# A change to a kernel

A Trainium2 kernel in raw Bass. Each change is traced through the code before it is run; then its result is given, and at the end why.

## The inputs

From the reference program:

~~~python
kernel_name = 'mk_adaln_d2_jaxref_r8_0af8b9'
~~~

The reference program's inputs, by name, type and shape:

~~~text
L0_attn_x: float32 [4, 1024, 128]
L0_attn_qkv_w: float32 [128, 384]
L0_attn_qkv_b: float32 [384]
L0_attn_out_w: float32 [128, 128]
L0_attn_out_b: float32 [128]
L0_attn_proj: float32 [16, 8, 64]
L0_ffn_Wr: float32 [128, 64]
L0_ffn_br: float32 [64]
L0_ffn_Wup: float32 [64, 128, 32]
L0_ffn_bup: float32 [64, 32]
L0_ffn_Wgate: float32 [64, 128, 32]
L0_ffn_bgate: float32 [64, 32]
L0_ffn_Wdown: float32 [64, 32, 128]
L0_ffn_bdown: float32 [64, 128]
L0_c: float32 [4, 128]
L0_wmod: float32 [128, 768]
L1_attn_W_qkv: float32 [384, 128]
L1_attn_W_out: float32 [128, 128]
L1_attn_b_out: float32 [128]
L1_ffn_w_gate: float32 [352, 128]
L1_ffn_w_up: float32 [352, 128]
L1_ffn_w_down: float32 [128, 352]
L1_c: float32 [4, 128]
L1_wmod: float32 [128, 768]
~~~

## The kernel

This version passes the check below. Parts that the changes do not touch are left out, as marked.

~~~python
from contextlib import ExitStack
import concourse.bass as bass
from concourse import mybir
F32 = mybir.dt.float32
F16 = mybir.dt.float16
BF16 = mybir.dt.bfloat16
U32 = mybir.dt.uint32
ALU = mybir.AluOpType
ACT = mybir.ActivationFunctionType
AX = mybir.AxisListType
ds = bass.ds
P = 128
NB = 4
L = 1024
T = NB * L
ST = 512
# ... lines 17 to 19 left out
E, HH = 64, 32
GS, NG = 64, T // 64
BUDGET = NG * 16
EBLK = E * HH // P
FS = 32768.0
LN_EPS = 1e-5
FIRST = 1
I_FF = 352
NBLK = [128, 128, 96]
QW = 6 * P + I_FF
class Chain:
    def __init__(self, eng, sem, turn=None, per=0, first=0):
        self.eng, self.sem, self.turn, self.per, self.n, self.first = eng, sem, turn, per, 0, first
    def __call__(self, ins):
        self.n += 1
        ins.then_inc(self.sem, 1)
        base = 0 if self.turn is None else self.turn * self.per
        self.eng.wait_ge(self.sem, base + self.first + self.n)
    def end(self):
        assert self.turn is None or self.n == self.per, self.n
def split_mm(nc, out, w_hi, w_lo, x_hi, x_lo, start=True, stop=True):
    nc.tensor.matmul(out, w_hi, x_hi, start=start, stop=False)
    nc.tensor.matmul(out, w_lo, x_hi, start=False, stop=False)
    return nc.tensor.matmul(out, w_hi, x_lo, start=False, stop=stop)
def blocks(ap):
# ... lines 45 to 67 stand in the diff
    x_t = x.rearrange("b (s p) d -> (b s) p d", p=P)
    out_t = out.rearrange("b (s p) d -> (b s) p d", p=P)
    ctx = ExitStack()
    with ctx:
        def sb(name, shape, dt=F32):
            return ctx.enter_context(nc.sbuf_tensor(name, shape, dt))
        def scoped(stage):
# ... lines 75 to 79 left out
            def clear():
                nums = sorted(h.num for h in taken)
                runs = [n for n in nums if n - 1 not in nums]
                for first in runs:
                    last = next(n for n in nums if n >= first and n + 1 not in nums)
                    nc.gpsimd.sem_clear(range(first, last + 1))
                nc.all_engine_barrier()
            def sem(name):
                taken.append(stage.enter_context(nc.semaphore(name)))
                return taken[-1]
            stage.callback(clear)
            return sem, stand
        banks = ctx.enter_context(nc.psum_tensor("bank", [P, 8, ST], F32))
        bank = [banks[:, i, :] for i in range(8)]
        XT = sb("XT", [P, T])
        Hhi, Hlo = sb("Hhi", [P, T], F16), sb("Hlo", [P, T], F16)
        ident = sb("ident", [P, P])
# ... lines 97 to 102 stand in the diff
        Wqkv = [sb(f"Wqkv{j}", [P, 3 * P], F16) for j in "hl"]
        projbd = sb("projbd", [P, NH * MF])
        bqk = sb("bqk", [P, 2])
        identb, above = sb("identb", [P, P], BF16), sb("above", [P, P], BF16)
        bv = sb("bv", [P, P])
        Wo0 = sb("Wo0", [P, P])
        causal = sb("causal", [P, P])
        Wrs = [sb(f"Wrs{j}", [P, E], F16) for j in "hl"]
        brb = sb("brb", [P, E])
        RS = sb("RS", [P, T // 2])
        keys = sb("keys", [P, T // 2])
        F2 = sb("F2", [P, T], F16)
# ... lines 115 to 125 left out
        def layer_norm_steps(tag, tmp, sem, l, j0, h32=None):
            NJ = 4
            def tb(name, dt=F32):
                return [tmp.enter_context(nc.sbuf_tensor(f"{tag}_{name}{j}", [P, ST], dt)) for j in range(NJ)]
            sq, rs, xn = tb("sq"), tb("rs"), tb("xn")
            hf = tb("hf") if h32 is None else None
            cen, var = bank[0:4], bank[4:8]
            s_cen, s_sq, s_var, s_ln, s_rs, s_xn, s_h, s_hi, s_lo = (
                sem(f"{tag}_{n}") for n in ("cen", "sq", "var", "ln", "rs", "xn", "h", "hi", "lo"))
            cols = lambda t, j: ds(t * NJ * ST + j * ST, ST)
            def on_pe(pe, t):
                for j in range(NJ):
                    pe.wait_ge(s_xn, FIRST + t * NJ)
# ... lines 139 to 145 left out
            def on_act(act, t):
# ... lines 147 to 149 left out
                for j in range(NJ):
                    act.wait_ge(s_var, FIRST + t * NJ + j + 1)
                    act.wait_ge(s_xn, FIRST + t * NJ)
# ... lines 153 to 156 left out
                for j in range(NJ):
                    b = t * 2 + j // 2
                    act.wait_ge(s_xn, FIRST + t * NJ + j + 1)
                    dst = Hhi if h32 is None else h32
                    act.nop(nofuse=True)
                    nc.scalar.activation(dst[:, cols(t, j)], xn[j][:], ACT.Identity,
                                         bias=mod[:, l, j0, ds(b, 1)],
                                         scale=mod[:, l, j0 + 1, ds(b, 1)]).then_inc(s_hi, 1)
            def on_dve(dve, t):
                for j in range(NJ):
# ... lines 167 to 169 left out
                    nc.vector.tensor_tensor(xn[j][:], cen[j][:, :], rs[j][:], ALU.mult).then_inc(s_xn, 1)
                    if h32 is None:
                        dve.wait_ge(s_xn, FIRST + t * NJ + j + 1)
                        dve.wait_ge(s_lo, FIRST + t * NJ)
                        nc.vector.tensor_scalar(hf[j][:], xn[j][:], mod[:, l, j0 + 1, ds(b, 1)],
                                                mod[:, l, j0, ds(b, 1)], ALU.mult, ALU.add).then_inc(s_h, 1)
                if h32 is None:
                    for j in range(NJ):
                        dve.wait_ge(s_hi, FIRST + t * NJ + j + 1)
                        dve.wait_ge(s_h, FIRST + t * NJ + j + 1)
                        nc.vector.tensor_tensor(Hlo[:, cols(t, j)], hf[j][:], Hhi[:, cols(t, j)],
                                                ALU.subtract).then_inc(s_lo, 1)
# ... lines 182 to 201 left out
        with ExitStack() as tmp:
            sem, _ = scoped(tmp)
            ln_sem, ln_stand = scoped(tmp)
            def tb(name, shape, dt=F32):
                return tmp.enter_context(nc.sbuf_tensor(name, shape, dt))
# ... lines 207 to 211 left out
            wr_f, bd_f = tb("wr_f", [P, E]), tb("bd_f", [P, P])
            wu_f, wg_f = tb("wu_f", [P, E * HH]), tb("wg_f", [P, E * HH])
            w1_f, wo1_f = tb("w1_f", [P, 3, P]), tb("wo1_f", [P, P])
# ... lines 215 to 220 stand in the diff
            s_mods = sem("prep_mods")
            s_load = sem("prep_load")
            s_wo = sem("prep_wo")
# ... lines 224 to 228 left out
            s_q4, s_tr = sem("prep_q4"), sem("prep_tr")
            s_dve, s_lnd = sem("prep_dve"), sem("prep_lnd")
            s_x = [sem(f"prep_x{i}") for i in range(8)]
# ... lines 232 to 238 stand in the diff
                @block.sync
                def _(sp):
                    def load(which, s, dst, src):
                        sp.dma_start(dst, src).then_inc(s, 16)
# ... lines 243 to 253 left out
                    sp.wait_ge(s_zero, 2)
# ... lines 255 to 272 left out
                    sp.wait_ge(s_wo, n_load[4])
                @block.gpsimd
                def _(pool):
# ... lines 276 to 279 left out
                    step(nc.gpsimd.memset(ident[:], 1.0))
                    step(nc.gpsimd.affine_select(out=ident[:], in_=ident[:], compare_op=ALU.is_equal, fill=0.0,
# ... lines 282 to 287 left out
                                                 base=0, pattern=[[-1, P]], channel_multiplier=1))
                    step(nc.gpsimd.memset(above[:], 0.0))
                    step(nc.gpsimd.affine_select(out=above[:], in_=above[:], compare_op=ALU.is_ge, fill=-3e38,
# ... lines 291 to 296 stand in the diff
                        v = spread[E * part:E * part + E, :, :].rearrange("p k (a c) -> p k a c", c=HH)
                        step(nc.gpsimd.affine_select(out=v, in_=v, compare_op=ALU.is_equal, fill=0.0, base=0,
                                                     pattern=[[-4, EBLK], [-1, 4], [0, HH]], channel_multiplier=1))
                    assert step.n == N_CONST
                    pool.wait_ge(s_ew, n_load[1])
                    step = Chain(pool, s_pool)
                    for (hi, lo), src in ((Wrs, wr_f), (Wu, wu_f), (bd, bd_f)):
                        step(nc.gpsimd.tensor_scalar(src[:], src[:], WS, None, ALU.mult))
                        step(nc.gpsimd.tensor_copy(hi[:], src[:]))
                        step(nc.gpsimd.tensor_tensor(lo[:], src[:], hi[:], ALU.subtract))
                    step(nc.gpsimd.tensor_scalar(bg[:], bg[:], WS, None, ALU.mult))
                @block.scalar
                def _(act):
                    for i in range(8):
                        act.dma_start(xin[:, i], x_t[4 * i:4 * i + 4].rearrange("s p d -> p s d")).then_inc(s_x[i], 16)
                    for i in range(8):
                        act.wait_ge(s_xt[i % 2], i // 2 + 1)
                        nc.scalar.copy(XT[:, i * ST:(i + 1) * ST], bank[i % 2][:, :]).then_inc(s_xtd[i % 2], 1)
# ... lines 315 to 320 left out
                def _(pe):
# ... lines 322 to 335 left out
                    pe.wait_ge(s_dve, 1)
# ... lines 337 to 345 left out
                    nc.tensor.transpose(bank[4][:, 3 * P:4 * P], wo1_f[:], ident[:]).then_inc(s_tr, 1)
# ... lines 347 to 355 left out
                def _(dve):
                    step = Chain(dve, s_dve)
                    dve.wait_ge(s_const, N_CONST)
# ... lines 359 to 379 left out
                    fp4_quant(nc, step, wq_n[:], wq_q[:], QW, work).then_inc(s_q4, 1)
# ... lines 381 to 393 left out
        SORT_LOCAL = []
# ... lines 395 to 403 left out
        def compare_exchange(dst, src, size, flip):
# ... lines 405 to 407 left out
            first, second = a[:, :, 0:m], a[:, :, m:size]
# ... lines 409 to 412 left out
        def sort_local(dve, a, stepped, base, pads, scores_in, first, last):
            own = slice(a * SORTED_RUN, (a + 1) * SORTED_RUN)
            for i in range(first, last):
# ... lines 416 to 419 left out
                src = RS[:, own] if i == 0 else pads[(i + 1) % 2][:]
                dst = keys[:, own] if i == len(SORT_LOCAL) - 1 else pads[i % 2][:]
                compare_exchange(dst, src, *SORT_LOCAL[i]).then_inc(stepped, 1)
        class Router:
            def __init__(self, tag, tmp, sem):
                def tb(name, shape):
                    return tmp.enter_context(nc.sbuf_tensor(f"{tag}_{name}", shape, F32))
# ... lines 427 to 440 left out
            def variance(self, pe, ps, u):
                pe.wait_ge(*self.done(u, "sq"))
                nc.tensor.matmul(ps, mean_w[:], self.sq[:], start=True, stop=True).then_inc(self.s["var"], 1)
# ... lines 444 to 484 left out
                nc.vector.tensor_tensor(self.xn[:], self.xn[:], self.rs[:], ALU.mult).then_inc(self.s["xn"], 1)
# ... lines 486 to 505 left out
            def divide_by_sum(self, dve, u):
                step = Chain(dve, self.s["dve"], u, 4, FIRST + 2)
                ex, rc = self.pr, self.rc
# ... lines 509 to 516 left out
        def causal_attention():
            NCH, NU = T // P, T // ST
            with ExitStack() as tmp:
                sem, stand = scoped(tmp)
                def tb(name, shape):
                    return tmp.enter_context(nc.sbuf_tensor("att_" + name, shape, F32))
# ... lines 523 to 535 left out
                psF, psX, psO, psM = bank[0:4], bank[4:6], bank[6], bank[7]
# ... lines 537 to 545 left out
                SORTS = {}
                for a, counts in enumerate(([6, 6, 6, 6, 6, 5, 5, 5], [8, 8, 8, 7, 7, 7], [12, 11, 11, 11])):
                    first = 0
# ... lines 549 to 552 left out
                MERGES = {26: (0, 5), 27: (5, 5)}
                stand()
                with nc.Block() as block:
# ... lines 556 to 561 left out
                    def _(pe):
# ... lines 563 to 642 left out
                        def by_token(t):
                            pe.wait_ge(s_["Od"], FIRST + t + 1)
                            for g in range(2):
                                m = nc.tensor.transpose(psM[:, g * P:(g + 1) * P], ob[:, g * P:(g + 1) * P], ident[:])
                            m.then_inc(s_["To"], 1)
# ... lines 648 to 720 left out
                    def _(act):
# ... lines 722 to 754 left out
                        def gated(s):
                            act.wait_ge(s_["Y"], FIRST + s + 1)
                            act.wait_ge(s_["xu"], FIRST + s)
                            nc.scalar.activation(yt[:], psM, ACT.Identity, bias=ga_bo[:, 0, s // 2:s // 2 + 1],
                                                 scale=mod[:, 0, 2, s // 2:s // 2 + 1]).then_inc(s_["yd"], 1)
# ... lines 760 to 795 left out
                    def _(dve):
# ... lines 797 to 837 left out
                        def sort(t, part):
                            if t in SORTS:
                                a, first, n = SORTS[t]
# ... lines 841 to 843 left out
                            if t in MERGES:
                                first, n = MERGES[t]
# ... lines 846 to 886 left out
        def route():
            ITEMS = T // ST * EBLK
# ... lines 889 to 891 left out
            BY_DVE = AT_SWAP + 10
            IN_ROUNDS, AHEAD = 12, 9
            NU_, NGT, NM = 9, 6, 4
            W = T // 2
            with ExitStack() as tmp:
                sem, stand = scoped(tmp)
                def tb(name, shape, dt=F32):
                    return tmp.enter_context(nc.sbuf_tensor("so_" + name, shape, dt))
# ... lines 900 to 923 left out
                psU, psG = bank[1:4], bank[4:7]
# ... lines 925 to 927 left out
                s_pc, s_dve, s_top = sem("so_pc"), sem("so_dve"), sem("so_top")
# ... lines 929 to 937 left out
                def gate_taken(eng, m):
                    if m >= BY_DVE:
                        eng.wait_ge(s_g, FIRST + m - BY_DVE + 1)
                    elif m >= 0:
                        eng.wait_ge(s_made, FIRST + m + 1)
                stand(dma=s_store)
                with nc.allow_low_precision("counts up to 2048, exact in float16"), nc.Block() as block:
# ... lines 945 to 973 left out
                    def _(act):
# ... lines 975 to 978 left out
                        for m in range(ITEMS):
# ... lines 980 to 983 left out
                            nc.scalar.activation(u[m % NU_][:], psU[m % 3][:, :], ACT.Silu, bias=bu[:, k:k + 1],
                                                 scale=1.0 / WS).then_inc(s_u, 1)
                            if n >= 0:
                                act.wait_ge(s_G, FIRST + m + 1)
                                act.wait_ge(s_u, FIRST + m + 1)
                                if n >= NGT:
# ... lines 990 to 996 stand in the diff
                        for i in range(2):
                            cols = slice(i * W // 2, (i + 1) * W // 2)
# ... lines 999 to 1001 left out
                    def _(sp):
                        def store(first, last):
                            for m in range(first, last):
                                sp.wait_ge(s_made, FIRST + m + 1)
                                sp.dma_start(hidden[:, m // EBLK, m % EBLK, :], made[m % NM][:]).then_inc(s_store[m % NM], 16)
                        store(0, AT_SWAP)
                        sp.wait_ge(s_top, FIRST + 1)
                        sp.dma_start(other[0:E, :], key[1][E:P, :]).then_inc(s_sw, 16)
                        sp.dma_start(other[E:P, :], key[1][0:E, :]).then_inc(s_sw, 16)
                        store(AT_SWAP, ITEMS)
                        for part, src, s in ((0, fhi, s_f), (1, flo, s_fl)):
                            sp.wait_ge(s, FIRST + 2)
                            for half in range(2):
                                dst = F2[E * part:E * part + E, :].rearrange("p (c a t) -> p c a t", a=2, t=P)
                                sp.dma_start(dst[:, :, half, :], src[E * half:E * half + E, :].rearrange(
                                    "p (c t) -> p c t", t=P)).then_inc(s_f2, 16)
                        sp.wait_ge(s_f2, FIRST + 64)
                        for i in range(NM):
                            sp.wait_ge(s_store[i], 16 + 16 * (ITEMS // NM))
                    @block.tensor
                    def _(pe):
                        rt.centre(pe, bank[0], LAST, 0)
                        rt.variance(pe, bank[7], 0)
                        def up_and_gate(first, last):
                            for m in range(first, last):
                                tile, k = m // EBLK, m % EBLK
                                cols, w = slice(tile * ST, tile * ST + ST), slice(k * P, k * P + P)
                                if m > 2:
                                    pe.wait_ge(s_u, FIRST + m - 2)
                                split_mm(nc, psU[m % 3][:, :], Wu[0][:, w], Wu[1][:, w], Hhi[:, cols],
                                         Hlo[:, cols]).then_inc(s_U, 1)
                                gate_taken(pe, m - 3)
                                split_mm(nc, psG[m % 3][:, :], Wg[0][:, w], Wg[1][:, w], Hhi[:, cols],
                                         Hlo[:, cols]).then_inc(s_G, 1)
# ... lines 1036 to 1038 left out
                        at = BY_DVE + AHEAD
# ... lines 1040 to 1042 left out
                        for r in range(ROUNDS):
# ... lines 1044 to 1047 left out
                            up_and_gate(at, at + n)
                            at += n
                        pe.wait_ge(s_eq, FIRST + 1)
                        nc.tensor.matmul(bank[0][:, 0:32], ones16[:], gt[:], start=True, stop=True)
                        nc.tensor.matmul(bank[0][:, 32:64], first_half[:], eq[:], start=True, stop=True)
                        nc.tensor.matmul(bank[0][:, 64:96], below[:], eq[:], start=True, stop=True)
                        nc.tensor.matmul(bank[0][:, 96:128], same_half[:], eq[:], start=True, stop=True).then_inc(s_pe, 1)
# ... lines 1055 to 1067 stand in the diff
                        rt.normalise(dve, LAST, 0)
                        rt.h_low(dve, LAST, 0)
                        rt.less_maximum(dve, bank[7], 0)
# ... lines 1071 to 1091 left out
                        cur, at = key[0], 0
                        def exchange(size, flip, cols=slice(0, W)):
                            nonlocal cur, at
                            at = 1 - at
# ... lines 1096 to 1113 left out
                        cur, at = key[0], 0
# ... lines 1115 to 1123 left out
                        for r in range(ROUNDS):
# ... lines 1125 to 1128 left out
                            nc.vector.tensor_reduce(cnt[:], cmp_[:], AX.X, ALU.add).then_inc(s_cnt, 1)
# ... lines 1130 to 1145 left out
                        nc.vector.tensor_reduce(vv[:, 0:1], gm, AX.X, ALU.min).then_inc(s_vh, 1)
# ... lines 1147 to 1152 left out
                        nc.vector.tensor_reduce(cg16[:], cg[:], AX.X, ALU.max).then_inc(s_cg, 1)
# ... lines 1154 to 1159 left out
                        nc.vector.tensor_reduce(ends[:], run[:, :, P - 1:P], AX.X, ALU.max).then_inc(s_ends, 1)
# ... lines 1161 to 1175 left out
                        for half in range(2):
                            cols = slice(half * W // 2, (half + 1) * W // 2)
                            dve.wait_ge(s_f, FIRST + half + 1)
                            nc.vector.scalar_tensor_tensor(flo[:, cols], other[:, cols], FS, fhi[:, cols], ALU.mult,
                                                           ALU.subtract).then_inc(s_fl, 1)
        def experts():
            NT, AHEAD = T // ST, 2
            with ExitStack() as tmp:
                sem, stand = scoped(tmp)
                def tb(name, n, shape=[P, ST]):
                    return [tmp.enter_context(nc.sbuf_tensor(f"ex_{name}{j}", shape, F32)) for j in range(n)]
                pg, hh = tb("pg", 4, [P, 2, ST]), tb("hh", 4)
                rec, y = tb("rec", 2), tb("y", 1)[0]
                sq, rs, xn, hf = (tb(n, 1)[0] for n in ("sq", "rs", "xn", "hf"))
                psW, psY, psD = bank[0:4], bank[4:6], bank[6]
                psC, psV = bank[7], bank[6]
                s_W, s_hh, s_dn = ([sem(f"ex_{n}{j}") for j in range(4)] for n in ("W", "hh", "dn"))
                s_pg = [sem(f"ex_pg{i}") for i in range(4)]
                s_D, s_dd, s_rec, s_y, s_x = (sem("ex_" + n) for n in ("D", "dd", "rec", "y", "x"))
                s_cen, s_sq, s_var, s_ln, s_rs, s_xn, s_h, s_hi, s_lo = (
                    sem("ex_" + n) for n in ("cen", "sq", "var", "ln", "rs", "xn", "h", "hi", "lo"))
                def upto(eng, s, n):
                    if not isinstance(n, int) or n > 0:
                        eng.wait_ge(s, FIRST + n)
# ... lines 1200 to 1206 left out
                with nc.Block() as block:
                    @block.sync
                    def _(sp):
# ... lines 1210 to 1212 left out
                        def buffer_used(t, i):
                            for k in (2 * i, 2 * i + 1):
                                sp.wait_ge(s_hh[k % 4], FIRST + t * 4 + k // 4 + 1)
# ... lines 1216 to 1332 left out
        def linear_attention():
            EPS = 1e-6
            NT, CH = T // ST, ST // P
            with ExitStack() as tmp:
                sem, stand = scoped(tmp)
                def tb(name, shape):
                    return tmp.enter_context(nc.sbuf_tensor("la_" + name, shape, F32))
# ... lines 1340 to 1344 left out
                at, atT, ot = ([tb(f"{n}{j}", [P, ST]) for j in range(2)] for n in ("at", "atT", "ot"))
# ... lines 1346 to 1348 left out
                s_nd, s_dn, s_rd, s_at, s_t, s_tc, s_o, s_ot, s_x = (
                    sem("la_" + n) for n in ("nd", "dn", "rd", "at", "t", "tc", "o", "ot", "x"))
                def upto(eng, s, n):
                    if n > 0:
                        eng.wait_ge(s, FIRST + n)
                stand()
                psQ, psKV, psA = bank[0:2], bank[2:6], bank[6]
                with nc.Block() as block:
# ... lines 1357 to 1387 left out
                    def _(act):
                        with act.Fori(0, NB) as b:
                            for c in range(NC):
# ... lines 1391 to 1393 left out
                                nc.scalar.copy(vt[i][:, 0:P], psKV[i][:, P:2 * P]).then_inc(s_v[i], 1)
# ... lines 1395 to 1411 left out
                psN, psD, psT, psO = bank[0:2], bank[2:4], bank[4:6], bank[6:8]
                with nc.Block() as block:
# ... lines 1414 to 1446 left out
                    def _(act):
                        for t in range(NT + 1):
                            if t < NT:
                                upto(act, s_t, t + 1)
                                upto(act, s_o, t - 1)
                                nc.scalar.copy(atT[t % 2][:], psT[t % 2][:, :]).then_inc(s_tc, 1)
# ... lines 1453 to 1460 left out
                    def _(dve):
                        for t in range(NT + 2):
                            if t < NT:
# ... lines 1464 to 1468 left out
                                nc.vector.reciprocal(rd[j][:], dn[j][:]).then_inc(s_rd, 1)
# ... lines 1470 to 1475 left out
                            if t > 1:
                                own = slice((t - 2) * ST, (t - 1) * ST)
                                upto(dve, s_ot, t - 1)
                                nc.vector.tensor_tensor(XT[:, own], XT[:, own], ot[t % 2][:], ALU.add).then_inc(s_x, 1)
        def fp4_network():
            CH = ST // P
            NT = T // ST
            with ExitStack() as tmp:
                sem, stand = scoped(tmp)
                def tb(name, shape, dt=F32):
                    return tmp.enter_context(nc.sbuf_tensor("ff_" + name, shape, dt))
                hs, xq, xqT = tb("hs", [P, ST]), tb("xq", [P, ST]), tb("xqT", [P, ST])
                sg = [tb(f"sg{i}", [P, I_FF]) for i in range(2)]
                hh, hq = tb("hh", [P, CH * I_FF]), tb("hq", [P, CH * I_FF])
                hqT, xo, ot = tb("hqT", [P, 3, ST]), tb("xo", [P, ST]), tb("ot", [P, CH, P])
# ... lines 1491 to 1526 stand in the diff
                        def gate_up(t, c):
                            upto(pe, s_e2, t + 1)
                            upto(pe, s_m, t * CH + c - 1)
# ... lines 1530 to 1543 stand in the diff
                            for k, n in enumerate(NBLK):
                                m = nc.tensor.matmul(psY[:, :], wdT[0:n, k, :], hqT[0:n, k, :], start=k == 0, stop=k == 2)
                            m.then_inc(s_Y, 1)
                        def out_by_token(t):
                            upto(pe, s_e4, t)
                            upto(pe, s_xo, t + 1)
                            for c in range(CH):
                                m = nc.tensor.transpose(psX[:, c * P:(c + 1) * P], xo[:, c * P:(c + 1) * P], ident[:])
                            m.then_inc(s_T4, 1)
                        def prologue():
                            by_token(0)
                            by_token(1)
                            quantised_back(0)
                            for c in range(CH):
                                gate_up(0, c)
                            by_token(2)
                            quantised_back(1)
                            gate_up(1, 0)
                            gate_up(1, 1)
                        def turn(t, follow, behind):
# ... lines 1564 to 1588 stand in the diff
                            nc.scalar.copy(xqT[:], psX[:, :]).then_inc(s_e2, 1)
                        def silu(t, c):
# ... lines 1591 to 1601 stand in the diff
                            nc.scalar.copy(ot[:].rearrange("p c d -> p (c d)"), psX[:, :]).then_inc(s_e4, 1)
                        def prologue():
                            take_h(0)
                            take_h(1)
                            take_x(0)
                            for c in range(CH):
                                silu(0, c)
                            take_h(2)
                            take_x(1)
# ... lines 1611 to 1696 stand in the diff
        experts()
        linear_attention()
        H32 = sb("H32", [P, T])
        layer_norm("ln3", 1, 3, H32)
# ... lines 1701 to 1723 left out
~~~

## The check

Each version is built for the chip and then run in the instruction-level simulator with its race detector on. The run must end, and the outputs must be finite and agree with the reference within bounds. A version can fail by a data race, a semaphore race, a deadlock, NaN or inf, wrong values, a read of memory that it has not written, or a refusal by the build. The simulator fills memory that was never written with NaN and refuses most reads of bytes that still belong to an earlier tile.

## Change 1, to the kernel above

~~~diff
--- before.py
+++ after.py
@@ -45,23 +45,34 @@
     return ap.rearrange("p (b k) -> p b k", k=16)
 def by_block(ap):
     return ap.unsqueeze(2).to_broadcast([P, ap.shape[1], 16])
-def fp4_rounding(nc, step, src, n, w):
-    sc, rc, xn, m = w["sc"][:, 0:n // 16], w["rc"][:, 0:n // 16], w["xn"][:, 0:n], w["m"][:, 0:n]
-    step(nc.vector.tensor_reduce(sc, blocks(src), AX.X, ALU.max, apply_absolute_value=True))
-    step(nc.vector.tensor_scalar(sc, sc, 1.0 / 6.0, 1e-12, ALU.mult, ALU.max))
-    step(nc.vector.reciprocal(rc, sc))
-    step(nc.vector.tensor_scalar(rc, rc, 1.0 - 2.0 ** -24, None, ALU.mult))
-    step(nc.vector.tensor_tensor(blocks(xn), blocks(src), by_block(rc), ALU.mult))
+def fp4_scales(nc, step, src, n, w):
+    sc, rc = w["sc"][:, 0:n // 16], w["rc"][:, 0:n // 16]
+    mx = w.get("mx", sc)
+    step(nc.vector.tensor_reduce(mx, blocks(src), AX.X, ALU.max, apply_absolute_value=True))
+    step(nc.vector.scalar_tensor_tensor(sc, mx, 1.0 / 6.0, w["tiny"][:, 0:n // 16], ALU.mult, ALU.max))
+    return nc.vector.reciprocal(rc, sc)
+def fp4_divide(nc, src, n, w):
+    return nc.vector.scalar_tensor_tensor(blocks(w["xn"][:, 0:n]), blocks(src), 1.0 - 2.0 ** -24,
+                                          by_block(w["rc"][:, 0:n // 16]), ALU.mult, ALU.mult)
+def fp4_normalise(nc, step, src, n, w):
+    step(fp4_scales(nc, step, src, n, w))
+    return fp4_divide(nc, src, n, w)
+NORMALISE_STEPS = 3
+def fp4_grid(nc, step, n, w):
+    xn, m = w["xn"][:, 0:n], w["m"][:, 0:n]
     step(nc.vector.tensor_scalar(m.bitcast(U32), xn.bitcast(U32), 0x7F800000, None, ALU.bitwise_and))
     step(nc.vector.tensor_scalar(m, m, 1.0, 1.5 * 2.0 ** 22, ALU.max, ALU.mult))
     return nc.vector.tensor_tensor(xn, xn, m, ALU.add)
-ROUNDING_STEPS = 7
-def fp4_quant(nc, step, src, dst, n, w):
+GRID_STEPS = 2
+def fp4_scale(nc, step, dst, n, w):
     xn = w["xn"][:, 0:n]
-    step(fp4_rounding(nc, step, src, n, w))
     step(nc.vector.tensor_tensor(xn, xn, w["m"][:, 0:n], ALU.subtract))
     return nc.vector.tensor_tensor(blocks(dst), blocks(xn), by_block(w["sc"][:, 0:n // 16]), ALU.mult)
-FP4_STEPS = ROUNDING_STEPS + 2
+SCALE_STEPS = 1
+def fp4_quant(nc, step, src, dst, n, w):
+    step(fp4_normalise(nc, step, src, n, w))
+    step(fp4_grid(nc, step, n, w))
+    return fp4_scale(nc, step, dst, n, w)
 def program(nc, x, qkv_w, qkv_b, out_w, out_b, proj, Wr, br, Wup, bup, Wgate, bgate, Wdown, bdown,
             c0, wmod0, W_qkv1, W_out1, b_out1, w_gate, w_up, w_down, c1, wmod1, out):
     hidden = nc.dram_tensor("hidden", (P, T // ST, EBLK, ST), F32, kind="Internal").ap()
@@ -97,6 +108,7 @@
         mean_w = sb("mean_w", [P, P])
         centre_w = sb("centre_w", [P, P])
         eps_ln = sb("eps_ln", [P, 1])
+        tiny = sb("tiny", [P, ST // P * I_FF // 16])
         mod = sb("mod", [P, 2, 6, NB])
         ga_bo = sb("ga_bo", [P, 2, NB])
         gb_tile = sb("gb_tile", [P, NB, L // ST])
@@ -215,6 +227,7 @@
             wq_n, wq_q = tb("wq_n", [P, QW]), tb("wq_q", [P, QW])
             work = {k: tb("prep_" + k, [P, QW]) for k in ("xn", "m")}
             work |= {k: tb("prep_" + k, [P, QW // 16]) for k in ("sc", "rc")}
+            work["tiny"] = tiny
             xin = tb("xin", [P, 8, 4, P])
             s_zero = sem("prep_zero")
             s_const = sem("prep_const")
@@ -232,7 +245,7 @@
             s_xt = [sem(f"prep_xt{i}") for i in range(2)]
             s_xtd = [sem(f"prep_xtd{i}") for i in range(2)]
             n_load = [0, 0, 0, 0, 0]
-            N_CONST = 14
+            N_CONST = 15
             ln_pe, ln_act, ln_dve = layer_norm_steps("ln0", tmp, ln_sem, 0, 0)
             ln_stand()
             with nc.allow_non_contiguous_dma("small transposed weights"), nc.Block() as block:
@@ -291,6 +304,7 @@
                                                  base=0, pattern=[[1, P]], channel_multiplier=-1))
                     step(nc.gpsimd.memset(mean_w[:], 1.0 / P))
                     step(nc.gpsimd.memset(eps_ln[:], LN_EPS))
+                    step(nc.gpsimd.memset(tiny[:], 1e-12))
                     step(nc.gpsimd.memset(ones16[:], 1.0))
                     step(nc.gpsimd.memset(spread[:], 1.0))
                     for part in range(2):
@@ -990,7 +1004,7 @@
                                     act.wait_ge(s_made, FIRST + m - NGT + 1)
                                 nc.scalar.activation(g[n % NGT][:], psG[m % 3][:, :], ACT.Identity,
                                                      bias=bg[:, k:k + 1]).then_inc(s_g, 1)
-                            if n == 24:
+                            if n == 20:
                                 act.wait_ge(s_vh, FIRST + 1)
                                 act.dma_start(vv[0:E, 1:2], vv[E:P, 0:1]).then_inc(s_vo, 16)
                                 act.dma_start(vv[E:P, 1:2], vv[0:E, 0:1]).then_inc(s_vo, 16)
@@ -1055,13 +1069,13 @@
                         up_and_gate(at, at + 1)
                         pe.wait_ge(s_sel, FIRST + 1)
                         nc.tensor.matmul(bank[0][:, 128:160], same_e[:], sel[:], start=True, stop=True).then_inc(s_ne, 1)
-                        up_and_gate(at + 1, at + 4)
+                        up_and_gate(at + 1, at + 7)
                         pe.wait_ge(s_cg, FIRST + 1)
                         nc.tensor.matmul(bank[0][:, 160:161], same_e[:], cg16[:], start=True, stop=True).then_inc(s_cgt, 1)
-                        up_and_gate(at + 4, at + 7)
+                        up_and_gate(at + 7, at + 9)
                         pe.wait_ge(s_ends, FIRST + 1)
                         nc.tensor.matmul(bank[0][:, 176:192], swap[:], ends[:], start=True, stop=True).then_inc(s_ofs, 1)
-                        up_and_gate(at + 7, ITEMS)
+                        up_and_gate(at + 9, ITEMS)
                     @block.vector
                     def _(dve):
                         rt.take_centred(dve, bank[0], 0)
@@ -1491,36 +1505,37 @@
                 work_x = {k: tb(k, [P, ST]) for k in ("xn", "m")}
                 work_x |= {k: tb(k, [P, ST // 16]) for k in ("sc", "rc")}
                 work_h = {k: tb(k + "_h", [P, CH * I_FF]) for k in ("xn", "m")}
-                work_h |= {k: tb(k + "_h", [P, CH * I_FF // 16]) for k in ("sc", "rc")}
+                work_h["rc"] = tb("rc_h", [P, CH * I_FF // 16])
+                work_x["tiny"] = work_h["tiny"] = tiny
+                sc_h = [tb(f"sc_h{i}", [P, CH * I_FF // 16]) for i in range(2)]
+                work_h = [work_h | {"sc": sc_h[i]} for i in range(2)]
                 psH, psX, psT, psY = bank[0], bank[1], bank[6], bank[7]
                 psG, psU = (bank[2], bank[4]), (bank[3], bank[5])
+                mx_x, mx_h = {"mx": psX[:, 0:ST // 16]}, {"mx": psU[0][:, 0:CH * I_FF // 16]}
                 s_hs, s_T1, s_xq, s_T2, s_e2, s_GU, s_sg, s_m, s_T3, s_e3, s_hq, s_Y, s_xo, s_T4, s_e4, s_out, s_dve = (
                     sem("ff_" + n) for n in ("hs", "T1", "xq", "T2", "e2", "GU", "sg", "m", "T3", "e3", "hq", "Y", "xo",
                                              "T4", "e4", "out", "dve"))
-                s_round, s_grid = sem("ff_round"), sem("ff_grid")
+                s_xn, s_hn, s_round, s_grid = (sem("ff_" + n) for n in ("xn", "hn", "round", "grid"))
                 def upto(eng, s, n):
                     if not isinstance(n, int) or n > 0:
                         eng.wait_ge(s, FIRST + n)
-                def turns(eng, prologue, turn):
+                def turns(prologue, turn):
                     prologue()
-                    turn(0, 3, False)
-                    with eng.Fori(0, NT - 4) as r:
-                        turn(r + 1, 3, True)
-                    for t in range(NT - 3, NT):
-                        turn(t, NT - 1 - t, True)
+                    for t in range(NT):
+                        turn(t, NT - 1 - t, t > 0)
                 stand(dma=(s_out,))
                 with nc.Block() as block:
                     @block.tensor
                     def _(pe):
                         def by_token(t):
                             upto(pe, s_hs, t + 1)
-                            upto(pe, s_xq, t)
+                            upto(pe, s_xn, t)
                             for c in range(CH):
                                 m = nc.tensor.transpose(psH[:, c * P:(c + 1) * P], hs[:, c * P:(c + 1) * P], ident[:])
                             m.then_inc(s_T1, 1)
                         def quantised_back(t):
                             upto(pe, s_xq, t + 1)
-                            upto(pe, s_e4, t - 3)
+                            upto(pe, s_e4, t - 2)
                             for c in range(CH):
                                 m = nc.tensor.transpose(psX[:, c * P:(c + 1) * P], xq[:, c * P:(c + 1) * P], ident[:])
                             m.then_inc(s_T2, 1)
@@ -1530,14 +1545,15 @@
                             x_c = xqT[:, c * P:(c + 1) * P]
                             nc.tensor.matmul(psG[c % 2][:, 0:I_FF], x_c, wgT[:], start=True, stop=True)
                             nc.tensor.matmul(psU[c % 2][:, 0:I_FF], x_c, wuT[:], start=True, stop=True).then_inc(s_GU, 1)
-                        def hidden_back(t):
+                        def hidden_back(t, k, ps):
+                            n = NBLK[k]
                             upto(pe, s_hq, t + 1)
-                            for k, n in enumerate(NBLK):
+                            if ps is psT:
                                 upto(pe, s_e3, t * 3 + k)
-                                for c in range(CH):
-                                    at = c * I_FF + k * P
-                                    m = nc.tensor.transpose(psT[0:n, c * P:(c + 1) * P], hq[:, at:at + n], ident[:])
-                                m.then_inc(s_T3, 1)
+                            for c in range(CH):
+                                at = c * I_FF + k * P
+                                m = nc.tensor.transpose(ps[0:n, c * P:(c + 1) * P], hq[:, at:at + n], ident[:])
+                            m.then_inc(s_T3, 1)
                         def down(t):
                             upto(pe, s_e3, t * 3 + 3)
                             upto(pe, s_xo, t)
@@ -1564,25 +1580,27 @@
                             if follow > 0:
                                 gate_up(t + 1, 2)
                                 gate_up(t + 1, 3)
+                            if follow > 2:
+                                by_token(t + 3)
+                            if behind:
+                                out_by_token(t - 1)
+                            hidden_back(t, 0, psT)
                             if follow > 1:
                                 quantised_back(t + 2)
-                            if follow > 2:
-                                by_token(t + 3)
-                            hidden_back(t)
+                            hidden_back(t, 1, psT if follow > 0 else psH)
                             if follow > 1:
                                 gate_up(t + 2, 0)
+                            hidden_back(t, 2, psT if follow > 0 else psU[0])
+                            if follow > 1:
                                 gate_up(t + 2, 1)
                             down(t)
-                            if behind:
-                                out_by_token(t - 1)
-                        turns(pe, prologue, turn)
+                        turns(prologue, turn)
                         out_by_token(NT - 1)
                     @block.scalar
                     def _(act):
                         def take_h(t):
                             upto(act, s_T1, t)
-                            act.nop(nofuse=True)
-                            nc.scalar.copy(hs[:], H32[:, ds(t * ST, ST)]).then_inc(s_hs, 1)
+                            nc.scalar.copy(hs[:], H32[:, t * ST:(t + 1) * ST]).then_inc(s_hs, 1)
                         def take_x(t):
                             upto(act, s_T2, t + 1)
                             upto(act, s_GU, t * CH)
@@ -1591,11 +1609,11 @@
                             upto(act, s_GU, t * CH + c + 1)
                             upto(act, s_m, t * CH + c - 1)
                             nc.scalar.activation(sg[c % 2][:], psG[c % 2][:, 0:I_FF], ACT.Silu).then_inc(s_sg, 1)
-                        def take_hidden(t):
+                        def take_hidden(t, k, ps):
+                            n = NBLK[k]
                             upto(act, s_Y, t)
-                            for k, n in enumerate(NBLK):
-                                upto(act, s_T3, t * 3 + k + 1)
-                                nc.scalar.copy(hqT[0:n, k, :], psT[0:n, :]).then_inc(s_e3, 1)
+                            upto(act, s_T3, t * 3 + k + 1)
+                            nc.scalar.copy(hqT[0:n, k, :], ps[0:n, :]).then_inc(s_e3, 1)
                         def take_out(t):
                             upto(act, s_T4, t + 1)
                             act.wait_ge(s_out, 16 + t * 16)
@@ -1611,86 +1629,103 @@
                             silu(1, 0)
                             silu(1, 1)
                         def turn(t, follow, behind):
+                            if follow > 2:
+                                take_h(t + 3)
                             if follow > 0:
                                 silu(t + 1, 2)
                                 silu(t + 1, 3)
-                            if follow > 2:
-                                take_h(t + 3)
+                            if behind:
+                                take_out(t - 1)
+                            take_hidden(t, 0, psT)
                             if follow > 1:
                                 take_x(t + 2)
-                            take_hidden(t)
+                            take_hidden(t, 1, psT if follow > 0 else psH)
                             if follow > 1:
                                 silu(t + 2, 0)
+                            take_hidden(t, 2, psT if follow > 0 else psU[0])
+                            if follow > 1:
                                 silu(t + 2, 1)
-                            if behind:
-                                take_out(t - 1)
-                        turns(act, prologue, turn)
+                        turns(prologue, turn)
                         take_out(NT - 1)
                     @block.vector
                     def _(dve):
                         step = Chain(dve, s_dve, first=FIRST)
                         gate = gb_tile[:].rearrange("p b j -> p (b j)")
+                        def normalise_x(t):
+                            upto(dve, s_T1, t + 1)
+                            if t > 1:
+                                upto(dve, s_e2, t)
+                                upto(dve, s_e4, t - 3)
+                            fp4_normalise(nc, step, psH[:, :], ST, work_x | (mx_x if t > 1 else {})).then_inc(s_xn, 1)
                         def quantise_x(t):
-                            upto(dve, s_T1, t + 1)
+                            upto(dve, s_xn, t + 1)
+                            step(fp4_grid(nc, step, ST, work_x))
                             upto(dve, s_T2, t)
-                            fp4_quant(nc, step, psH[:, :], xq[:], ST, work_x).then_inc(s_xq, 1)
+                            fp4_scale(nc, step, xq[:], ST, work_x).then_inc(s_xq, 1)
                             upto(dve, s_xq, t + 1)
                         def gated(t, c):
                             upto(dve, s_sg, t * CH + c + 1)
                             nc.vector.tensor_tensor(hh[:, c * I_FF:(c + 1) * I_FF], sg[c % 2][:],
                                                     psU[c % 2][:, 0:I_FF], ALU.mult).then_inc(s_m, 1)
+                        def hidden_scales(t):
+                            upto(dve, s_m, t * CH + CH)
+                            step(fp4_scales(nc, step, hh[:], CH * I_FF, work_h[t % 2] | (mx_h if t > 0 else {})))
                         def quantise_hidden(t):
-                            upto(dve, s_m, t * CH + CH)
                             upto(dve, s_hq, t)
-                            fp4_rounding(nc, step, hh[:], CH * I_FF, work_h).then_inc(s_round, 1)
+                            fp4_divide(nc, hh[:], CH * I_FF, work_h[t % 2]).then_inc(s_hn, 1)
+                            upto(dve, s_hn, t + 1)
+                            fp4_grid(nc, step, CH * I_FF, work_h[t % 2]).then_inc(s_round, 1)
+                        def scale_hidden(t):
+                            upto(dve, s_round, t + 1)
+                            upto(dve, s_T3, t * 3)
+                            fp4_scale(nc, step, hq[:], CH * I_FF, work_h[t % 2]).then_inc(s_hq, 1)
                         def add_x(t):
                             upto(dve, s_Y, t + 1)
                             upto(dve, s_T4, t)
-                            nc.vector.scalar_tensor_tensor(xo[:], psY[:, :], gate[:, ds(t, 1)], XT[:, ds(t * ST, ST)],
+                            nc.vector.scalar_tensor_tensor(xo[:], psY[:, :], gate[:, t:t + 1], XT[:, t * ST:(t + 1) * ST],
                                                            ALU.mult, ALU.add).then_inc(s_xo, 1)
                         def prologue():
-                            quantise_x(0)
-                            quantise_x(1)
+                            for t in range(2):
+                                normalise_x(t)
+                                quantise_x(t)
                             for c in range(CH):
                                 gated(0, c)
-                        def turn(t, ahead1, ahead2, behind):
+                            hidden_scales(0)
+                        def turn(t, follow, behind):
                             quantise_hidden(t)
-                            if ahead1:
+                            if follow == 0:
+                                scale_hidden(t)
+                            if follow > 0:
                                 gated(t + 1, 0)
                                 gated(t + 1, 1)
-                            if ahead2:
-                                quantise_x(t + 2)
+                            if follow > 1:
+                                normalise_x(t + 2)
+                            if follow > 0:
+                                gated(t + 1, 2)
                             if behind:
                                 add_x(t - 1)
-                            if ahead1:
-                                gated(t + 1, 2)
+                            if follow > 0:
                                 gated(t + 1, 3)
-                        prologue()
-                        turn(0, True, True, False)
-                        before = step.n
-                        with dve.Fori(0, NT - 3) as r:
-                            step = Chain(dve, s_dve, r, ROUNDING_STEPS + FP4_STEPS, FIRST + before)
-                            turn(r + 1, True, True, True)
-                            step.end()
-                        step = Chain(dve, s_dve, first=FIRST + before + (NT - 3) * (ROUNDING_STEPS + FP4_STEPS))
-                        turn(NT - 2, True, False, True)
-                        turn(NT - 1, False, False, True)
+                                hidden_scales(t + 1)
+                            if follow > 1:
+                                quantise_x(t + 2)
+                        turns(prologue, turn)
                         add_x(NT - 1)
                     @block.gpsimd
                     def _(pool):
-                        with pool.Fori(0, NT) as t:
-                            xn, n = work_h["xn"], CH * I_FF
+                        for t in range(NT - 1):
+                            w, n = work_h[t % 2], CH * I_FF
                             pool.wait_ge(s_round, FIRST + t + 1)
-                            nc.gpsimd.tensor_tensor(xn[:], xn[:], work_h["m"][:], ALU.subtract).then_inc(s_grid, 1)
+                            nc.gpsimd.tensor_tensor(w["xn"][:], w["xn"][:], w["m"][:], ALU.subtract).then_inc(s_grid, 1)
                             pool.wait_ge(s_grid, FIRST + t + 1)
-                            pool.wait_ge(s_T3, FIRST + t * 3)
-                            nc.gpsimd.tensor_tensor(blocks(hq[:]), blocks(xn[:]), by_block(work_h["sc"][:]),
+                            upto(pool, s_T3, t * 3)
+                            nc.gpsimd.tensor_tensor(blocks(hq[:]), blocks(w["xn"][:]), by_block(w["sc"][:]),
                                                     ALU.mult).then_inc(s_hq, 1)
                     @block.sync
                     def _(sp):
-                        with sp.Fori(0, NT) as t:
+                        for t in range(NT):
                             sp.wait_ge(s_e4, FIRST + t + 1)
-                            sp.dma_start(out_t[ds(t * CH, CH)].rearrange("c p d -> p c d"), ot[:]).then_inc(s_out, 16)
+                            sp.dma_start(out_t[t * CH:(t + 1) * CH].rearrange("c p d -> p c d"), ot[:]).then_inc(s_out, 16)
                         sp.wait_ge(s_out, 16 + NT * 16)
         causal_attention()
         route()
~~~

### Trace

1. The hunks, in order.
 - fp4 helpers: three-instruction scales, a fused divide, and separate grid and scale parts; an optional `mx` scratch, and a new operand `tiny`.
 - Persistent `tiny` [128, 88] float32; `work["tiny"]`; `N_CONST` 14 to 15; one more memset on gpsimd.
 - `route`: vv DMAs move from `n == 24` to `n == 20`; PE splits move from at+4, at+7 to at+7, at+9.
 - `fp4_network`: loops unrolled; `sc_h` doubled; `mx` in psX (bank 1) and psU[0] (bank 3); new semaphores `s_xn`, `s_hn`; PE, ACT and DVE turns reordered; last-turn transposes go to psT, psH and psU[0].

2. New operands. `scalar_tensor_tensor(sc, mx, 1.0 / 6.0, tiny...)` follows the argument order already used by `add_x`. With `mx` in PSUM, `tiny` is in SBUF; in the divide, psH is PSUM and rc is SBUF. The Trainium skill's PSUM page permits a VectorE instruction at most one PSUM tensor input, so both are legal. The `mx` writes are float32, a 4-byte dtype, as PSUM writes require. SBUF input pairs all start at partition 0.
 Widths: tiny has 4*352//16 = 88 columns; prep needs 1120/16 = 70, x needs 32, hidden needs 88.

3. Is `tiny` written before its first read? The memset is one extra `step` before `assert step.n == N_CONST`, so the count rises by one to 15. DVE does `dve.wait_ge(s_const, N_CONST)` before `fp4_quant`. Any hidden wait on a middle count of `s_const` is left out. Prep's chain in `fp4_quant` falls from 9 steps to 8: reduce, scale, reciprocal, divide, and, max, add, subtract. The printed consumer waits on `s_q4`, or on `s_dve` at 1, which precedes the quantiser's steps or is met by any first step as before.

4. Arithmetic. The factor 1 - 2^-24 moves from rc to src. On float32 it lowers any normal value by one unit in the last place in either location, so the product differs only at the last bits. Only a value almost on a rounding tie could change its code. Zero blocks still have the 1e-12 floor. Closed as far as the bounds are known.

5. `route`: can ACT, parked at `n == 20`, starve the producer of `s_vh`? Taking the printed names, `at` starts at BY_DVE + 9; if the rounds issue IN_ROUNDS = 12, PE has issued through BY_DVE + 20 before it waits on `s_eq`. Item m needs ACT's items m-3, so this far PE needs n up to 17. Item `at` (+21) needs n = 18. Thus ACT reaches n = 20 and PE reaches even the `s_sel` matmul without ACT passing n = 20.
 The longer run `up_and_gate(at + 1, at + 7)` needs n = 24, but DVE writes `vv` with `s_vh` before the `cg16` reduce that signals `s_cg`, so `s_vh` cannot need the `cgt` matmul behind that run. ACT then proceeds. AT_SWAP and the lines computing the per-round n are left out, so at+9 against ITEMS = 128 is not checkable.

6. `fp4_network`, psH. NT = 8. `by_token(t)` now waits `s_xn` at t. The reduce is stepped, and the divide, psH's last reader, increments `s_xn`. So bank 0 is free. The normalised xn stays in work_x from `normalise_x(t+2)` to `quantise_x(t+2)`; between them only hidden buffers, hh and xo are written by DVE. xq is protected by `upto(dve, s_T2, t)` before `fp4_scale`.

7. psX now has DVE, PE and ACT users. At turn t, `normalise_x(t+2)` waits `s_e2` at t+2 (take_x(t+1)) and `s_e4` at t-1 (take_out(t-2)). Can `out_by_token(t-1)` overwrite `mx`? It needs `s_xo` at t, incremented by `add_x(t-1)`, issued after the stepped read of `mx`. For t=3: normalise_x(5) waits e2 5, e4 2; out_by_token(2) waits xo 3. Then `quantised_back(5)` waits e4 3, which is take_out(2) done. The tightened `t - 2` covers the moved out_by_token. At t=6, with no normalise, gate_up(7,0) in turn 5 already made PE wait for `s_e2` 8. Closed.

8. psU[0]: `hidden_scales(t+1)` writes `mx` after gated(t+1,3). PE's gate_up(t+2,0) has `upto(pe, s_m, t * CH + c - 1)`, which for it is 4t+7, met by gated(t+1,2), too early. Is there a race? The same function also waits `s_e2` at t+3. That needs take_x(t+2), then quantised_back(t+2), then `s_xq` t+3, issued by `quantise_x(t+2)` after the stepped scales. For t=0: gate_up(2,0) needs e2 3, which needs xq 3, after hidden_scales(1). For t=5: gate_up(7,0) needs xq 8, after hidden_scales(6). For t=6 no gate_up follows. The race is closed by `s_e2`.

9. Hidden buffers. xn_h and m_h are single: the divide waits `s_hq` at t, so Pool's item t-1 is done. rc_h is rewritten by hidden_scales(t+1) after the divide, waited with `s_hn`. sc_h[(t+1)%2] was read by Pool for t-1, also covered by `s_hq` t. hh is overwritten by gated(t+1,0) after `s_hn`. Pool reads xn, m and sc after `s_round`.

10. The last turn. Pool runs t = 0..6, giving `s_hq` 7 above FIRST; DVE's `scale_hidden(7)` gives 8, after `upto(dve, s_hq, 7)`, so the two incrementing engines are ordered. It waits `s_T3` 21 before writing hq. hidden_back(7, 1, psH) and (7, 2, psU[0]) follow `s_hq` 8; normalise_x(7) and hidden_scales(7) precede that on DVE with waits. ACT copies the same banks after T3 23 and 24; down(7) waits e3 24.

11. Deadlock walk, turn t.
 - ACT take_h(t+3) needs T1 t+3, from the previous PE turn.
 - PE gate_up(t+1,2) needs gated(t+1,0), after quantise_hidden(t), whose `s_hq` t needs earlier work only.
 - by_token(t+3) needs take_h(t+3), first on ACT, and normalise_x(t+2), whose e2 and e4 are from the previous turn.
 - out_by_token(t-1) needs add_x(t-1), which needs silu(t+1,2), already ahead on ACT.
 - hidden_back(t,0) needs Pool; quantised_back(t+2) needs take_out(t-1) and quantise_x(t+2); take_out precedes take_hidden(t,0) and take_x.
 - hidden_back k=1 and k=2 need the preceding take_hidden, each earlier on ACT; gate_up(t+2,0) needs take_x(t+2), also earlier.
 - down(t) needs take_hidden(t,2), before silu(t+2,1).
 No cycle. The prologue checks too: gate_up(1,1) needs m 4, gated(0,3), which DVE does before hidden_scales(0).

12. Semaphores and bookkeeping. `s_xn` and `s_hn` are created before `stand(...)`, so they get the FIRST base. `s_dve` is one continuous Chain, valid in unrolled code. The removed `act.nop` went with a register-held slice that is now static. SBUF growth is 352 bytes for tiny and 352 for the second sc_h, which is small.

13. Weighing. No printed line yields a fault. The riskiest access is the `mx` scratch in psU[0], where the `s_m` wait alone is too weak and `upto(pe, s_e2, t + 1)` closes it through `s_xq`. Residual risk lies in route's left-out counts and in near-tie rounding. The forecast is a pass.

Verdict before the run: it passes the check (chance of passing: 83 in 100).

### Result

The version passed the check. It also gave the right result on a Trainium2 chip.

## Why change 1 passed

A near version failed with a data race:

~~~text
PsumBankConflict: PSUM bank conflict (core 0): PE WRITE(bank) and the earlier DVE READ(bank) both use PSUM bank 5, partitions 0-31, and nothing orders them: the earlier instruction is DVE instruction #1279 and engine PE is only synchronized with DVE instructions through #1276.
Prior Instruction I-12039 : DVE Reciprocal wait:S[ff_dve]>=10 out=[dt.float32@ff_rc_set:[[32, 128], [1, 32]]] in=[dt.float32@bank_set+2912:[[4096, 128], [1, 32]]]  update:S[ff_dve]++1
[cut]
~~~

From that version to this one:

~~~diff
--- before.py
+++ after.py
@@ -48,6 +48,7 @@
 def fp4_scales(nc, step, src, n, w):
     sc, rc = w["sc"][:, 0:n // 16], w["rc"][:, 0:n // 16]
-    step(nc.vector.tensor_reduce(sc, blocks(src), AX.X, ALU.max, apply_absolute_value=True))
-    step(nc.vector.scalar_tensor_tensor(sc, sc, 1.0 / 6.0, w["tiny"][:, 0:n // 16], ALU.mult, ALU.max))
+    mx = w.get("mx", sc)
+    step(nc.vector.tensor_reduce(mx, blocks(src), AX.X, ALU.max, apply_absolute_value=True))
+    step(nc.vector.scalar_tensor_tensor(sc, mx, 1.0 / 6.0, w["tiny"][:, 0:n // 16], ALU.mult, ALU.max))
     return nc.vector.reciprocal(rc, sc)
 def fp4_divide(nc, src, n, w):
@@ -1503,5 +1504,5 @@
                 hqT, xo, ot = tb("hqT", [P, 3, ST]), tb("xo", [P, ST]), tb("ot", [P, CH, P])
                 work_x = {k: tb(k, [P, ST]) for k in ("xn", "m")}
-                work_x["rc"] = tb("rc", [P, ST // 16])
+                work_x |= {k: tb(k, [P, ST // 16]) for k in ("sc", "rc")}
                 work_h = {k: tb(k + "_h", [P, CH * I_FF]) for k in ("xn", "m")}
                 work_h["rc"] = tb("rc_h", [P, CH * I_FF // 16])
@@ -1511,5 +1512,5 @@
                 psH, psX, psT, psY = bank[0], bank[1], bank[6], bank[7]
                 psG, psU = (bank[2], bank[4]), (bank[3], bank[5])
-                work_x["sc"] = bank[5][:, I_FF:I_FF + ST // 16]
+                mx_x, mx_h = {"mx": psX[:, 0:ST // 16]}, {"mx": psU[0][:, 0:CH * I_FF // 16]}
                 s_hs, s_T1, s_xq, s_T2, s_e2, s_GU, s_sg, s_m, s_T3, s_e3, s_hq, s_Y, s_xo, s_T4, s_e4, s_out, s_dve = (
                     sem("ff_" + n) for n in ("hs", "T1", "xq", "T2", "e2", "GU", "sg", "m", "T3", "e3", "hq", "Y", "xo",
@@ -1653,5 +1654,8 @@
                         def normalise_x(t):
                             upto(dve, s_T1, t + 1)
-                            fp4_normalise(nc, step, psH[:, :], ST, work_x).then_inc(s_xn, 1)
+                            if t > 1:
+                                upto(dve, s_e2, t)
+                                upto(dve, s_e4, t - 3)
+                            fp4_normalise(nc, step, psH[:, :], ST, work_x | (mx_x if t > 1 else {})).then_inc(s_xn, 1)
                         def quantise_x(t):
                             upto(dve, s_xn, t + 1)
@@ -1666,5 +1670,5 @@
                         def hidden_scales(t):
                             upto(dve, s_m, t * CH + CH)
-                            step(fp4_scales(nc, step, hh[:], CH * I_FF, work_h[t % 2]))
+                            step(fp4_scales(nc, step, hh[:], CH * I_FF, work_h[t % 2] | (mx_h if t > 0 else {})))
                         def quantise_hidden(t):
                             upto(dve, s_hq, t)
~~~

The easiest place to break is DVE scratch in a PSUM bank that PE also writes. The near version had `work_x["sc"] = bank[5][:, I_FF:I_FF + ST // 16]`, and bank 5 is `psU[1]`. The operand offset 2912 is 5*512 + 352, so it misses the matmul's columns 0 to 351. The Trainium skill's PSUM page says engines must be kept apart by bank and quadrant, not by address, and the message reports that conflict.

The wait `S[ff_dve]>=10` belongs to the reciprocal of `normalise_x(1)`: seven steps for t = 0, two more, plus `FIRST`. The PE write is likely `gate_up(0, 1)`, which needs only `take_x(0)`. PE knows DVE through #1276, likely the `s_xq` increment of `quantise_x(0)`, three before #1279.

Here `sc` is in SBUF, and only the maximum visits PSUM. `mx_x if t > 1 else {}` keeps it out of PSUM in the unordered prologue, as `mx_h if t > 0 else {}` does for the hidden scales. Later, `upto(dve, s_e2, t)` and `upto(dve, s_e4, t - 3)` free psX first. `quantised_back` then waits on `s_xq`, `out_by_token` on `s_xo`, both incremented after the scratch is read. For psU[0], `gate_up` waits on `s_e2`, which follows `s_xq`.

The trace in hindsight. The forecast was right. Steps 7 and 8 decided it: they order the psX scratch by `s_e2`, `s_e4` and `s_xo`, and show that psU[0] rests on `s_e2` where `s_m` at 4t+7 comes too early. Neither step names the `t > 1` and `t > 0` choices that protect the prologue, which is where the near version failed. Step 5 assumed the round counts from `IN_ROUNDS`, and step 3 left hidden waits on `s_const` open. The simulator pass settles these for the check, along with the rounding doubt of step 4 and the cycle search of step 11. The chip run gave the right result as well.

To carry over. When vector scratch moves into a PSUM bank that TensorE also writes, trace every PE write to the whole bank, disjoint columns included, and check the prologue trips separately from the steady turns.
